# Feed-forward, decay-gated causal attention and second feed-forward over eight sequences

A Trainium2 kernel in Tile, and a series of changes to it. Each change is traced through the code, then its result is given.

The kernel keeps all eight sequences in `xr` and runs `ffn_phase`, `attention_phase` and `ffn_phase` again on them, adding each result back into `xr`. Products that need more than one float32r pass are split into a high and a low part, and `mm3` adds three matmuls in PSUM. In `attention_phase`, `plan` lists small calls by slot and order, and the sorted list is issued under `tc.manual_schedule()`, so that one unit's scores overlap a later unit's preparation. `score` writes exponentials of transposed scores, and `weigh` multiplies them by `v`, whose extra column of ones gives the softmax denominator that `norm` divides by. Pools with a fixed number of slots hold the tiles, and a tile's first write waits until the readers of the slot's earlier tile are done.

## The inputs

The reference program's inputs, by name, type and shape:

~~~text
L0_attn_x: float32 [8, 512, 128]
L0_attn_Wq: float32 [128, 1024]
L0_attn_Wk: float32 [128, 1024]
L0_attn_Wv: float32 [128, 1024]
L0_attn_Wproj: float32 [1024, 128]
L0_attn_q_rms_w: float32 [64]
L0_attn_k_rms_w: float32 [64]
L0_attn_omega: float32 [16]
L0_attn_u: float32 [16, 64]
L0_ffn_W1: float32 [512, 128]
L0_ffn_b1: float32 [512]
L0_ffn_W2: float32 [128, 512]
L0_ffn_b2: float32 [128]
L0_ffn_scale: float32 []
~~~

## The kernel

This version passes the check below.

~~~python
from contextlib import ExitStack
import concourse.bass as bass
import concourse.tile as tile
from concourse import mybir
from concourse.masks import make_identity
from concourse._compat import with_exitstack
F32 = mybir.dt.float32
F32R = mybir.dt.float32r
F16 = mybir.dt.float16
AF = mybir.ActivationFunctionType
ALU = mybir.AluOpType
AX = mybir.AxisListType
PSUM = bass.MemoryType.PSUM
@with_exitstack
def kernel_body(
    ctx: ExitStack,
    tc: tile.TileContext,
    x: bass.AP,
    wq: bass.AP,
    wk: bass.AP,
    wv: bass.AP,
    wproj: bass.AP,
    q_rms_w: bass.AP,
    k_rms_w: bass.AP,
    omega: bass.AP,
    u: bass.AP,
    w1: bass.AP,
    b1: bass.AP,
    w2: bass.AP,
    b2: bass.AP,
    scale: bass.AP,
    out: bass.AP,
):
    nc = tc.nc
    B, T, C = x.shape
    H, D = u.shape
    P = 128
    NT = T // P
    HG = 4
    NG = H // HG
    GW = HG * D
    HID = w1.shape[0]
    NHC = HID // P
    EPS = 1e-5
    AUG = 256.0
    GMAX = 255.0
    const = ctx.enter_context(tc.tile_pool(name="const", bufs=1))
    ident = const.tile([P, P], F32, name="ident")
    make_identity(nc, ident)
    nhalf = const.tile([P, 8], F32, name="nhalf")
    nc.vector.memset(nhalf, -0.5)
    phalf = const.tile([P, H], F32, name="phalf")
    nc.vector.memset(phalf, 0.5)
    xr = const.tile([P, B * NT, C], F32, name="xr")
    for b in range(B):
        nc.sync.dma_start(
            xr[:, b * NT : (b + 1) * NT, :],
            x[b].rearrange("(t p) c -> p t c", p=P),
        )
    def layernorm(pool, b):
        mv = pool.tile([P, NT, 2], F32, name="mv")
        for t in range(NT):
            st = pool.tile([P, 6], F32, name="st")
            nc.vector.bn_stats(st, xr[:, b * NT + t, :])
            nc.vector.bn_aggr(mv[:, t, :], st)
        rstd = pool.tile([P, NT], F32, name="rstd")
        nc.gpsimd.tensor_scalar(rstd, mv[:, :, 1], EPS, None, ALU.add)
        nc.gpsimd.tensor_tensor(rstd, rstd, nhalf[:, :NT], ALU.pow)
        xn = pool.tile([P, NT, C], F32, name="xn")
        for t in range(NT):
            nc.vector.tensor_scalar(
                xn[:, t, :], xr[:, b * NT + t, :], mv[:, t, 0:1], rstd[:, t : t + 1],
                ALU.subtract, ALU.mult,
            )
        return xn
    def transpose_split(pool, ps_pool, ps_tag, xn):
        pt = ps_pool.tile([P, NT, P], F32, tag=ps_tag, name="pt")
        for t in range(NT):
            nc.tensor.transpose(pt[:, t, :], xn[:, t, :], ident)
        ptf = pt.rearrange("p t c -> p (t c)")
        hi = pool.tile([P, T], F32R, name="xh")
        lo = pool.tile([P, T], F32R, name="xl")
        nc.scalar.copy(hi, ptf)
        nc.vector.tensor_tensor(lo, ptf, hi.bitcast(F32), ALU.subtract)
        return hi, lo
    def mm3(o, sh, sl, mh, ml, start=True, stop=True):
        nc.tensor.matmul(o, sh, mh, start=start, stop=False)
        nc.tensor.matmul(o, sh, ml, start=False, stop=False)
        nc.tensor.matmul(o, sl, mh, start=False, stop=stop)
    def residual(pool, ps_pool, ps_tag, b, ot):
        pt = ps_pool.tile([P, NT, P], F32, tag=ps_tag, name="pr")
        for t in range(NT):
            nc.tensor.transpose(pt[:, t, :], ot[:, t * P : (t + 1) * P], ident)
        nc.vector.tensor_tensor(
            xr[:, b * NT : (b + 1) * NT, :], pt, xr[:, b * NT : (b + 1) * NT, :], ALU.add
        )
    w1t = const.tile([P, HID], F32, name="w1t")
    w2t = const.tile([P, HID], F32, name="w2t")
    b1c = const.tile([P, NHC], F32, name="b1c")
    b2h = const.tile([P, 1], F32, name="b2h")
    scl = const.tile([P, 1], F32, name="scl")
    emask = const.tile([4, 4, P], F32, name="emask")
    with tc.tile_pool(name="wload", bufs=1) as wl, tc.tile_pool(
        name="wps", bufs=2, space=PSUM
    ) as wps:
        w1s = wl.tile([P, NHC, C], F32, name="w1s")
        nc.sync.dma_start(w1s, w1.rearrange("(k p) c -> p k c", p=P))
        w2s = wl.tile([P, HID], F32, name="w2s")
        nc.sync.dma_start(w2s, w2)
        with nc.allow_non_contiguous_dma(reason="bias columns"):
            nc.gpsimd.dma_start(b1c, b1.rearrange("(k p) -> p k", p=P))
            nc.gpsimd.dma_start(b2h, b2.rearrange("(p o) -> p o", o=1))
        nc.gpsimd.dma_start(scl, scale.partition_broadcast(P))
        nc.vector.tensor_scalar(b2h, b2h, 0.5, None, ALU.mult)
        pw1 = wps.tile([P, HID], F32, name="pw")
        for k in range(NHC):
            nc.tensor.transpose(pw1[:, k * P : (k + 1) * P], w1s[:, k, :], ident)
        nc.scalar.copy(w1t, pw1)
        pw2 = wps.tile([P, HID], F32, name="pw")
        for k in range(NHC):
            nc.tensor.transpose(
                pw2[:, k * P : (k + 1) * P], w2s[:, k * P : (k + 1) * P], ident
            )
        nc.scalar.copy(w2t, pw2)
    nc.gpsimd.memset(emask, 1.0)
    nc.gpsimd.affine_select(
        emask, emask, pattern=[[1, 4], [0, P]], base=0, channel_multiplier=-1,
        compare_op=ALU.is_equal, fill=0.0,
    )
    wqkh = const.tile([P, NG, 2, GW], F32R, name="wqkh")
    wqkl = const.tile([P, NG, 2, GW], F32R, name="wqkl")
    GV = GW + HG
    wvh = const.tile([P, NG, GV], F32R, name="wvh")
    wvl = const.tile([P, NG, GV], F32R, name="wvl")
    wph = const.tile([P, H // 2, C], F32R, name="wph")
    wpl = const.tile([P, H // 2, C], F32R, name="wpl")
    kw = const.tile([P, D], F32, name="kw")
    om = const.tile([P, H], F32, name="om")
    def attn_weights():
        with tc.tile_pool(name="aload", bufs=1) as wl:
            for n, src in ((0, wq), (1, wk)):
                s = wl.tile([P, NG, GW], F32, tag="ws", name="ws", bufs=2)
                nc.sync.dma_start(s, src.rearrange("c (g n) -> c g n", g=NG))
                nc.scalar.copy(wqkh[:, :, n, :], s)
                nc.vector.tensor_tensor(
                    wqkl[:, :, n, :], s, wqkh[:, :, n, :].bitcast(F32), ALU.subtract
                )
                if n == 1:
                    ub = wl.tile([P, H, D], F32, name="ub")
                    nc.gpsimd.dma_start(ub, u.partition_broadcast(P))
                    wqb = wl.tile([P, D], F32, name="wqb")
                    wkb = wl.tile([P, D], F32, name="wkb")
                    nc.gpsimd.dma_start(wqb, q_rms_w.partition_broadcast(P))
                    nc.gpsimd.dma_start(wkb, k_rms_w.partition_broadcast(P))
                    nc.vector.scalar_tensor_tensor(kw, wqb, 0.125, wkb, ALU.mult, ALU.mult)
                    usq = wl.tile([P, H, D], F32, name="usq")
                    nc.scalar.activation(usq, ub, AF.Square)
                    un = wl.tile([P, H], F32, name="un")
                    nc.vector.tensor_reduce(un, usq, AX.X, ALU.add)
                    nc.gpsimd.tensor_tensor(un, un, phalf, ALU.pow)
                    nc.gpsimd.tensor_scalar(un, un, 1e-6, None, ALU.max)
                    ur = wl.tile([P, H], F32, name="ur")
                    nc.vector.reciprocal(ur, un)
                    nc.vector.tensor_scalar(ur, ur, 0.125, None, ALU.mult)
                    nc.vector.tensor_tensor(
                        ub, ub, ur[:, :, None].to_broadcast([P, H, D]), ALU.mult
                    )
                    nc.vector.tensor_tensor(
                        ub, ub, wkb[:, None, :].to_broadcast([P, H, D]), ALU.mult
                    )
                    sv = s.rearrange("p g (h d) -> p (g h) d", d=D)
                    nc.vector.tensor_tensor(ub, ub, sv, ALU.mult)
                    gc = wl.tile([P, H], F32, name="gc")
                    nc.vector.tensor_reduce(gc, ub, AX.X, ALU.add)
                    gcv = gc.rearrange("p (g h) -> p g h", h=HG)
                    nc.vector.tensor_copy(wvh[:, :, GW:], gcv)
                    nc.vector.tensor_tensor(
                        wvl[:, :, GW:], gcv, wvh[:, :, GW:].bitcast(F32), ALU.subtract
                    )
            s = wl.tile([P, NG, GW], F32, tag="ws", name="ws", bufs=2)
            nc.sync.dma_start(s, wv.rearrange("c (g n) -> c g n", g=NG))
            nc.scalar.copy(wvh[:, :, :GW], s)
            nc.vector.tensor_tensor(
                wvl[:, :, :GW], s, wvh[:, :, :GW].bitcast(F32), ALU.subtract
            )
            sp = wl.tile([P, H // 2, C], F32, tag="ws", name="ws", bufs=2)
            nc.sync.dma_start(sp, wproj.rearrange("(k p) c -> p k c", p=P))
            nc.scalar.copy(wph, sp)
            nc.vector.tensor_tensor(wpl, sp, wph.bitcast(F32), ALU.subtract)
            ob = wl.tile([P, H], F32, name="ob")
            nc.gpsimd.dma_start(ob, omega.partition_broadcast(P))
            oa = wl.tile([P, H], F32, name="oa")
            nc.vector.scalar_tensor_tensor(oa, ob, -1.0, ob, ALU.mult, ALU.min)
            nc.scalar.activation(oa, oa, AF.Exp)
            nc.scalar.activation(oa, oa, AF.Ln, bias=1.0)
            nc.vector.scalar_tensor_tensor(om, ob, 0.0, oa, ALU.max, ALU.add)
            for h in range(H):
                nc.gpsimd.tensor_scalar(
                    om[:, h : h + 1], om[:, h : h + 1], 2.0 ** (-0.5 * (h + 1)), None, ALU.mult
                )
    def ffn_phase(last):
        with ExitStack() as c2:
            pool = c2.enter_context(tc.tile_pool(name="ffn", bufs=2))
            ps = c2.enter_context(tc.tile_pool(name="fps", bufs=2, space=PSUM))
            for b in range(B):
                xn = layernorm(pool, b)
                lt = pool.tile([4, 4, C], F32, name="lt")
                for n, r0 in enumerate((1, 2, 9, 10)):
                    nc.sync.dma_start(lt[:, n, :], xn[r0 : r0 + 7 : 2, 0, :])
                e1 = pool.tile([4, 4, P], F32, name="e1")
                nc.gpsimd.tensor_tensor(
                    e1, lt[:, 0:1, :].to_broadcast([4, 4, P]), emask, ALU.mult
                )
                e2 = pool.tile([4, 4, 4, 32], F32, name="e2")
                nc.gpsimd.tensor_tensor(
                    e2,
                    lt[:, 2, :].rearrange("q (r c) -> q c r", c=4)[:, :, None, :]
                    .to_broadcast([4, 4, 4, 32]),
                    emask[:, :, 0:32][:, None, :, :].to_broadcast([4, 4, 4, 32]),
                    ALU.mult,
                )
                eff = []
                for n, (ee, wt) in enumerate(
                    ((e1.rearrange("q a b -> q (a b)"), w1t),
                     (e2.rearrange("q a b c -> q (a b c)"), w2t))
                ):
                    pe = ps.tile([P, HID], F32, tag="lora", name="pe")
                    nc.tensor.matmul(pe, lt[:, 1 + 2 * n, :], ee, start=True, stop=True)
                    we = pool.tile([P, HID], F32, name=f"we{n}")
                    nc.vector.scalar_tensor_tensor(we, pe, scl, wt, ALU.mult, ALU.add)
                    weh = pool.tile([P, HID], F32R, name=f"weh{n}")
                    wel = pool.tile([P, HID], F32R, name=f"wel{n}")
                    nc.scalar.copy(weh, we)
                    nc.gpsimd.tensor_tensor(wel, we, weh.bitcast(F32), ALU.subtract)
                    eff.append((weh, wel))
                (w1h, w1l), (w2h, w2l) = eff
                xh, xl = transpose_split(pool, ps, "tp", xn)
                po = ps.tile([P, T], F32, tag="po", name="po")
                gs = []
                for k in range(NHC):
                    ph = ps.tile([P, T], F32, tag="ph", name="ph")
                    ks = slice(k * P, (k + 1) * P)
                    mm3(ph, w1h[:, ks], w1l[:, ks], xh, xl)
                    g = pool.tile([P, T], F32, name="g")
                    nc.scalar.activation(g, ph, AF.Gelu, bias=b1c[:, k : k + 1])
                    gh = pool.tile([P, T], F32R, name="gh", bufs=4)
                    gl = pool.tile([P, T], F32R, name="gl", bufs=4)
                    nc.vector.tensor_copy(gh, g)
                    nc.vector.tensor_tensor(gl, g, gh.bitcast(F32), ALU.subtract)
                    gs.append((gh, gl))
                for k in range(NHC):
                    ks = slice(k * P, (k + 1) * P)
                    gh, gl = gs[k]
                    mm3(po, w2h[:, ks], w2l[:, ks], gh, gl, start=(k == 0), stop=(k == NHC - 1))
                ot = pool.tile([P, T], F32, name="ot")
                nc.scalar.activation(ot, po, AF.Identity, bias=b2h, scale=0.5)
                residual(pool, ps, "tp", b, ot)
                if last:
                    nc.sync.dma_start(
                        out[b].rearrange("(t p) c -> p t c", p=P),
                        xr[:, b * NT : (b + 1) * NT, :],
                    )
    def attention_phase():
        with ExitStack() as c2:
            keep = c2.enter_context(tc.tile_pool(name="akeep", bufs=1))
            pool = c2.enter_context(tc.tile_pool(name="attn", bufs=2))
            psq = c2.enter_context(tc.tile_pool(name="psq", bufs=3, space=PSUM))
            pss = c2.enter_context(tc.tile_pool(name="pss", bufs=2, space=PSUM))
            psa = c2.enter_context(tc.tile_pool(name="psa", bufs=2, space=PSUM))
            psp = c2.enter_context(tc.tile_pool(name="psp", bufs=1, space=PSUM))
            NS = 2 * HG
            W1 = NS * 2 * D
            TW = 2 * W1
            NF = 2
            m0 = 2 * NT + 2
            SB = 16
            NM = P // SB - 1
            class Stack:
                def __init__(self, n):
                    flat = keep.tile([P, NT * (TW + 2)], F16, name=f"flat{n}")
                    nc.vector.memset(flat, 0.0)
                    self.buf = flat[:, : NT * TW].rearrange("p (t x) -> p t x", t=NT)
                    reg2 = self.buf[:, :, W1:].rearrange(
                        "p t (n s d) -> p t n s d", n=NS, s=2
                    )
                    self.aug, self.hi2 = reg2[:, :, :, 0, :], reg2[:, :, :, 1, :]
                    diag = flat.rearrange("p (t x) -> p t x", t=NT)
                    self.diag = diag[:, :, W1 + HG * 2 * D : TW].rearrange(
                        "p t (n s) -> p t n s", n=HG
                    )
                def lo1(self, t):
                    pitch = W1 // 2 + D
                    w = self.buf[:, t, : 2 * pitch].rearrange("p (a x) -> p a x", a=2)
                    w = w[:, :, : W1 // 2].rearrange("p a (n x) -> p a n x", n=HG)
                    return w[:, :, :, :D]
                def hi1(self, t):
                    q = self.buf[:, t, : W1 // 2].rearrange("p (n x) -> p n x", n=HG)
                    k = self.buf[:, t, W1 // 2 : W1].rearrange("p (n x) -> p n x", n=HG)
                    return q[:, :, D:], k[:, :, :D]
            irow = keep.tile([P, NT, NT], F32, name="irow")
            nc.gpsimd.iota(
                irow, pattern=[[P, NT], [-P, NT]], base=0, channel_multiplier=1,
                allow_small_or_imprecise_dtypes=True,
            )
            prow = keep.tile([P, 1], F32, name="prow")
            nc.gpsimd.iota(
                prow, pattern=[[0, 1]], base=0, channel_multiplier=1,
                allow_small_or_imprecise_dtypes=True,
            )
            vm = keep.tile([P, 3, NM], F32, name="vm")
            nc.gpsimd.iota(
                vm[:, 0, :], pattern=[[-SB, NM]], base=-SB, channel_multiplier=1,
                allow_small_or_imprecise_dtypes=True,
            )
            nc.vector.tensor_scalar(vm[:, 1, :], vm[:, 0, :], 0.0, -30000.0, ALU.is_ge, ALU.mult)
            nc.vector.tensor_scalar(vm[:, 2, :], vm[:, 0, :], float(SB), None, ALU.is_lt)
            nc.vector.tensor_tensor(vm[:, 2, :], vm[:, 2, :], vm[:, 1, :], ALU.mult)
            nc.vector.tensor_scalar(vm[:, 1, :], vm[:, 0, :], 0.0, None, ALU.is_lt)
            stacks = []
            for f in range(NF):
                sk = Stack(f)
                stacks.append(sk)
                for n in range(HG):
                    for half in range(2):
                        nc.vector.tensor_scalar(
                            sk.aug[:, :, n, half : 2 * NT : 2], irow, 0.0, 1.0 / AUG,
                            ALU.max, ALU.mult,
                        )
                    nc.vector.memset(sk.aug[:, :, n, 2 * NT : 2 * NT + 2], 1.0)
                for t in range(NT):
                    for a in range(2):
                        nc.vector.tensor_copy(
                            sk.aug[:, t, a * HG : (a + 1) * HG, m0 + t * NM : m0 + (t + 1) * NM],
                            vm[:, 1 + a, :][:, None, :].to_broadcast([P, HG, NM]),
                        )
            rall = keep.tile([P, B * H, NT], F32, name="rall")
            gall = keep.tile([P, B * NG, NT, HG], F32, name="gall")
            tc.keep_in_program_order(
                nc.scalar.preload_act_table_set("natural_log_exp_and_others")
            )
            plan = []
            def at(slot, order, fn, *args):
                plan.append((slot, order, len(plan), fn, args))
            xhl = {}
            U = {}
            pj = {}
            def ln_a(b):
                xhl[b] = layernorm(pool, b)
            def ln_b(b):
                xhl[b] = transpose_split(pool, psq, "q", xhl[b])
            def prep_pq(n, b, g, t):
                if t == 0:
                    U[n] = dict(
                        stk=pool.tile([P, NT, 2 * NS, P], F16, name="stk"),
                        v=pool.tile([P, NT, HG, D + 1], F32, name="v", bufs=3),
                        lg=pool.tile([P, NT, HG], F32, name="lg", bufs=3),
                    )
                    nc.gpsimd.memset(U[n]["v"][:, :, :, D : D + 1], 1.0)
                xh, xl = xhl[b]
                tsl = slice(t * P, (t + 1) * P)
                pq = psq.tile([P, NS, D], F32, tag="q", name="pq")
                mm3(
                    pq.rearrange("p n d -> p (n d)"), xh[:, tsl], xl[:, tsl],
                    wqkh[:, g].rearrange("p a n -> p (a n)"),
                    wqkl[:, g].rearrange("p a n -> p (a n)"),
                )
                sq = pool.tile([P, NS, D], F32, name="sq")
                nc.scalar.activation(sq, pq, AF.Square, scale=0.125)
                ss = pool.tile([P, NS], F32, name="ss")
                nc.vector.tensor_reduce(ss, sq, AX.X, ALU.add)
                nc.vector.tensor_scalar(ss, ss, EPS, None, ALU.add)
                r = pool.tile([P, NS], F32, name="r", bufs=3)
                nc.gpsimd.tensor_tensor(r, ss, nhalf[:, :NS], ALU.pow)
                U[n][t] = pq
                U[n][('r', t)] = r
            def prep_pv(n, b, g, t):
                xh, xl = xhl[b]
                tsl = slice(t * P, (t + 1) * P)
                pv = psq.tile([P, GV], F32, tag="q", name="pv")
                mm3(pv, xh[:, tsl], xl[:, tsl], wvh[:, g], wvl[:, g])
                nc.scalar.copy(
                    U[n]["v"][:, t, :, :D], pv[:, :GW].rearrange("p (h d) -> p h d", d=D)
                )
                nc.vector.tensor_tensor(
                    U[n]["lg"][:, t, :], pv[:, GW:], U[n][('r', t)][:, HG:], ALU.mult
                )
            def prep_qk(n, t):
                pq, r = U[n][t], U[n][('r', t)]
                qk = pool.tile([P, NS, D], F32, name="qk")
                nc.vector.tensor_tensor(
                    qk, pq, r[:, :, None].to_broadcast([P, NS, D]), ALU.mult
                )
                nc.gpsimd.tensor_tensor(
                    qk[:, HG:, :], qk[:, HG:, :],
                    kw[:, None, :].to_broadcast([P, HG, D]), ALU.mult,
                )
                U[n][t] = qk
            def prep_split(n, t):
                qk = U[n].pop(t)
                sk = stacks[n % NF]
                h2 = sk.hi2[:, t]
                nc.scalar.copy(h2, qk)
                hv = h2.rearrange("p (a n) d -> p a n d", a=2)
                nc.vector.tensor_tensor(
                    sk.lo1(t), qk.rearrange("p (a n) d -> p a n d", a=2), hv, ALU.subtract
                )
                for a, o in enumerate(sk.hi1(t)):
                    nc.vector.tensor_copy(o, hv[:, a])
            def gate_a(n):
                lg = U[n]["lg"]
                la = pool.tile([P, NT, HG], F32, name="la")
                nc.vector.scalar_tensor_tensor(la, lg, -1.0, lg, ALU.mult, ALU.min)
                nc.scalar.activation(la, la, AF.Exp)
                nc.scalar.activation(la, la, AF.Ln, bias=1.0)
                U[n]["la"] = la
            def gate_b(n, b, g):
                lg, la = U[n]["lg"], U[n]["la"]
                sk = stacks[n % NF]
                nc.vector.scalar_tensor_tensor(la, lg, 0.0, la, ALU.max, ALU.add)
                ga = gall[:, b * NG + g]
                nc.vector.tensor_tensor(
                    ga, la,
                    om[:, g * HG : (g + 1) * HG][:, None, :].to_broadcast([P, NT, HG]),
                    ALU.mult,
                )
                gm = pool.tile([P, NT, HG], F32, name="gm")
                nc.vector.tensor_scalar(gm, ga, GMAX, -AUG, ALU.min, ALU.mult)
                pg = pool.tile([P, NT, HG], F32, name="pg")
                nc.vector.tensor_scalar(pg, gm, prow, -1.0 / AUG, ALU.mult, ALU.mult)
                ko = sk.aug[:, :, HG:, :]
                nc.vector.tensor_copy(sk.diag[:, :, :, 0], gm)
                nc.vector.tensor_copy(ko[:, :, :, 2 * NT], pg)
                nc.vector.tensor_tensor(
                    sk.diag[:, :, :, 1], gm, sk.diag[:, :, :, 0], ALU.subtract
                )
                nc.vector.tensor_tensor(
                    ko[:, :, :, 2 * NT + 1], pg, ko[:, :, :, 2 * NT], ALU.subtract
                )
            def trans(n, t):
                nc.sync.dma_start_transpose(U[n]["stk"][:, t], stacks[n % NF].buf[:, t, :])
            def units(pr):
                hA, hB = 2 * pr, 2 * pr + 1
                return [
                    ((hA, 0, 0),),
                    ((hA, 1, 0), (hA, 3, 3)),
                    ((hA, 2, 0), (hB, 2, 2)),
                    ((hB, 0, 0),),
                    ((hB, 1, 0), (hB, 3, 3)),
                ]
            def score(n, pr, j):
                stk = U[n]["stk"]
                un = units(pr)[j]
                sc = pss.tile([P, NT, P], F32, tag="s", name="sc")
                pt = pool.tile([P, NT, P], F32, name="prob", bufs=5)
                for h, c, o in un:
                    for i in range(2):
                        nc.tensor.matmul(
                            sc[:, o : o + NT - c, :], stk[:, c, i * NS + HG + h, :],
                            stk[:, c:, i * NS + h, :], start=(i == 0), stop=(i == 1),
                        )
                nc.scalar.activation(pt, sc, AF.Exp)
                if len(un) == 1:
                    dg = pt[:, 0, :]
                    pat = [[1, P]]
                else:
                    dg = pt[:, 0 : un[1][2] + 1 : un[1][2], :]
                    pat = [[0, 2], [1, P]]
                nc.gpsimd.affine_select(
                    dg, dg, pattern=pat, base=0, channel_multiplier=-1,
                    compare_op=ALU.is_ge, fill=0.0,
                )
                U[n][("p", pr, j)] = pt
            ends = {}
            for j, un in enumerate(units(0)):
                for h, c, _ in un:
                    for t in range(c, NT):
                        ends.setdefault(h, [(j, c, t), None])[1] = (j, c, t)
            def weigh(n, pr, j):
                pt = U[n].pop(("p", pr, j))
                v = U[n]["v"]
                for h, c, o in units(pr)[j]:
                    if ("av", h) not in U[n]:
                        U[n][("av", h)] = psa.tile([P, NT, D + 1], F32, tag="a", name="av")
                    av = U[n][("av", h)]
                    for t in range(c, NT):
                        first, final = ends[h % 2]
                        nc.tensor.matmul(
                            av[:, t, :], pt[:, o + t - c, :], v[:, c, h, :],
                            start=(first == (j, c, t)), stop=(final == (j, c, t)),
                            skip_group_check=True,
                        )
            def norm(n, b, g, h):
                av = U[n].pop(("av", h))
                if h % 2 == 0:
                    U[n]["yn"] = pool.tile([P, NT, 2, D], F32, name="yn")
                rr = rall[:, b * H + g * HG + h, :]
                nc.vector.reciprocal(rr, av[:, :, D])
                nc.vector.tensor_tensor(
                    U[n]["yn"][:, :, h % 2, :], av[:, :, :D],
                    rr[:, :, None].to_broadcast([P, NT, D]), ALU.mult,
                )
            def ytr(n):
                yn = U[n]["yn"]
                py = psq.tile([P, NT, P], F32, tag="q", name="py")
                for t in range(NT):
                    nc.tensor.transpose(
                        py[:, t, :], yn[:, t].rearrange("p a d -> p (a d)"), ident
                    )
                pyf = py.rearrange("p t c -> p (t c)")
                yh = pool.tile([P, T], F32R, name="yh")
                yl = pool.tile([P, T], F32R, name="yl")
                nc.scalar.copy(yh, pyf)
                nc.vector.tensor_tensor(yl, pyf, yh.bitcast(F32), ALU.subtract)
                U[n]["y"] = (yh, yl)
            def proj(n, b, g, pr):
                yh, yl = U[n]["y"]
                k = g * (HG // 2) + pr
                if k == 0:
                    pj[b] = psp.tile([P, T], F32, tag="j", name="pj")
                mm3(pj[b], wph[:, k, :], wpl[:, k, :], yh, yl,
                    start=(k == 0), stop=(k == H // 2 - 1))
            def out_a(b):
                ot = pool.tile([P, T], F32, name="ot")
                nc.scalar.copy(ot, pj.pop(b))
                pj[b] = ot
            def out_b(b):
                residual(pool, psq, "q", b, pj.pop(b))
            us = [(b, g) for b in range(B) for g in range(NG)]
            S = 10
            LEAD = 20
            LAG = 2
            for n, (b, g) in enumerate(us):
                s0 = n * S
                p0 = s0 - LEAD
                if g == 0:
                    at(p0 - 4, 5, ln_a, b)
                    at(p0 - 2, 5, ln_b, b)
                for t in range(NT):
                    pt = p0 + (5 * t) // 2
                    at(pt, 3, prep_pq, n, b, g, t)
                    at(pt + 2, 3.2, prep_pv, n, b, g, t)
                    at(pt + 2, 3.1, prep_qk, n, t)
                    at(pt + 3, 3.3, prep_split, n, t)
                at(p0 + 10, 4, gate_a, n)
                at(p0 + 11, 4, gate_b, n, b, g)
                for t in range(NT):
                    at(p0 + 11, 5, trans, n, t)
                for pr in range(HG // 2):
                    for j in range(5):
                        k = s0 + 5 * pr + j
                        at(k, 1, score, n, pr, j)
                        at(k + LAG, 2, weigh, n, pr, j)
                    at(s0 + 5 * pr + 2 + LAG, 2.5, norm, n, b, g, 2 * pr)
                    at(s0 + 5 * pr + 4 + LAG, 2.5, norm, n, b, g, 2 * pr + 1)
                    at(s0 + 5 * pr + 5 + LAG, 2.6, ytr, n)
                    at(s0 + 5 * pr + 6 + LAG, 2.7, proj, n, b, g, pr)
                if g == NG - 1:
                    at(s0 + 2 * 5 + 2 + LAG, 0, out_a, b)
                    at(s0 + 2 * 5 + 3 + LAG, 2.8, out_b, b)
            with tc.manual_schedule():
                for _, _, _, fn, args in sorted(plan, key=lambda e: e[:3]):
                    fn(*args)
    ffn_phase(False)
    attn_weights()
    attention_phase()
    ffn_phase(True)
_INS = [
    "L0_attn_x", "L0_attn_Wq", "L0_attn_Wk", "L0_attn_Wv", "L0_attn_Wproj",
    "L0_attn_q_rms_w", "L0_attn_k_rms_w", "L0_attn_omega", "L0_attn_u",
    "L0_ffn_W1", "L0_ffn_b1", "L0_ffn_W2", "L0_ffn_b2", "L0_ffn_scale",
]
_OUTS = [((8, 512, 128), "float32")]
def kernel(**inputs):
    import numpy as _np
    import concourse.bacc as _bacc
    import concourse.tile as _tile
    from concourse import mybir as _mybir
    from concourse.bass_utils import run_bass_kernel_spmd as _run
    nc = _bacc.Bacc("TRN2", target_bir_lowering=False, num_devices=1)
    arrays, args = {}, []
    for name in _INS:
        a = _np.ascontiguousarray(inputs[name])
        if a.ndim == 0:
            a = a.reshape(1)
        arrays[f"in_{name}_dram"] = a
        args.append(
            nc.dram_tensor(
                f"in_{name}_dram", a.shape, _mybir.dt.from_np(a.dtype), kind="ExternalInput"
            ).ap()
        )
    for i, (shape, dtype) in enumerate(_OUTS):
        dt = _mybir.dt.from_np(_np.dtype(dtype))
        args.append(nc.dram_tensor(f"out_{i}_dram", shape, dt, kind="ExternalOutput").ap())
    with _tile.TileContext(nc) as tc:
        kernel_body(tc, *args)
    r = _run(nc, [arrays], core_ids=[0])
    got = tuple(r.results[0][f"out_{i}_dram"] for i in range(len(_OUTS)))
    return got[0]
~~~

## The check

Each version is built for the chip and then run in the instruction-level simulator with its race detector on. The run must end, and the outputs must be finite and agree with the reference within bounds. A version can fail by a data race (a PSUM bank conflict among them), a semaphore race, a deadlock, NaN or inf, wrong values, a read of memory that it has not written, or a refusal by the build. The simulator fills memory that was never written with NaN and refuses most reads of bytes that still belong to an earlier tile. Tile gives a tile its slot at its first write; tiles of one tag take their slots in the order in which the code first writes them, while other ready work may be reordered; a deadlock over slots is found when the kernel is built.

## Change 1, to the kernel above

~~~diff
--- before.py
+++ after.py
@@ -483,12 +483,13 @@
                         U[n][("av", h)] = psa.tile([P, NT, D + 1], F32, tag="a", name="av")
                     av = U[n][("av", h)]
                     for t in range(c, NT):
-                        first, final = ends[h % 2]
+                        first = c == 0
+                        lastc = c == (t if t < 2 else (2 if t == 2 else LASTC3[h % 2]))
                         nc.tensor.matmul(
                             av[:, t, :], pt[:, o + t - c, :], v[:, c, h, :],
-                            start=(first == (j, c, t)), stop=(final == (j, c, t)),
-                            skip_group_check=True,
+                            start=first, stop=lastc, skip_group_check=True,
                         )
+            LASTC3 = {0: 2, 1: 3}
             def norm(n, b, g, h):
                 av = U[n].pop(("av", h))
                 if h % 2 == 0:
~~~

The change replaces the `ends` lookup in `weigh` with flags computed from the chunk index, so `start` is set on every `c == 0` matmul and `stop` follows `LASTC3`. Two things are to be checked: whether each block `av[:, t, :]` keeps its written bits until its last chunk is added, and whether the `c == 0` matmul is the first write to `av` for both heads of `units(pr)`.

`av` is `[P, NT, D + 1]` in F32, 4 × 65 columns or 1,040 bytes, so its four blocks share one 2 KiB bank. For hA, chunk 0 issues four matmuls, and `first = c == 0` gives each of them `start`. The Trainium skill's page "PSUM — Partial Sum Buffer" states that such a matmul clears the written bits of the whole bank but not the data. After t = 3 only block 3 has its bits, so chunk 1 overwrites blocks 1 and 2. Their chunk-0 terms are lost silently.

`units(pr)` gives hB chunk 2 in j = 2 and chunk 0 in j = 3. `weigh(0, 0, 2)` thus makes the first write to head 1's `av` without `start`. Head 0's `av` awaits `norm`, so this tile takes the other `psa` slot.

`fps` had used all eight banks for 512-column tiles. Counted in code order, the second `psa` slot is the seventh bank, one of tag `ph`, whose 512-column matmuls left every bit set. The matmul therefore adds, and so reads bytes that an `ffn_phase` tile still owns. The simulator refuses that read; a chip would add stale data.

Verdict: it reads memory that it has not written, or goes out of bounds.

Result: the version read memory that it had not written, or went out of bounds.

~~~text
RuntimeError: Attempt to read data for psum tensor av_1551 (id: 101) accessed memory that's potentially conflicting with
  - ph_1014 (line 241, id: 72)
~~~

## Change 2, to the kernel above

~~~diff
--- before.py
+++ after.py
@@ -264,9 +264,10 @@
         with ExitStack() as c2:
             keep = c2.enter_context(tc.tile_pool(name="akeep", bufs=1))
             pool = c2.enter_context(tc.tile_pool(name="attn", bufs=2))
-            psq = c2.enter_context(tc.tile_pool(name="psq", bufs=3, space=PSUM))
+            psq = c2.enter_context(tc.tile_pool(name="psq", bufs=2, space=PSUM))
             pss = c2.enter_context(tc.tile_pool(name="pss", bufs=2, space=PSUM))
             psa = c2.enter_context(tc.tile_pool(name="psa", bufs=2, space=PSUM))
+            psm = c2.enter_context(tc.tile_pool(name="psm", bufs=1, space=PSUM))
             psp = c2.enter_context(tc.tile_pool(name="psp", bufs=1, space=PSUM))
             NS = 2 * HG
             W1 = NS * 2 * D
@@ -347,7 +348,7 @@
             def ln_a(b):
                 xhl[b] = layernorm(pool, b)
             def ln_b(b):
-                xhl[b] = transpose_split(pool, psq, "q", xhl[b])
+                xhl[b] = transpose_split(pool, psm, "m", xhl[b])
             def prep_pq(n, b, g, t):
                 if t == 0:
                     U[n] = dict(
@@ -376,7 +377,7 @@
             def prep_pv(n, b, g, t):
                 xh, xl = xhl[b]
                 tsl = slice(t * P, (t + 1) * P)
-                pv = psq.tile([P, GV], F32, tag="q", name="pv")
+                pv = psm.tile([P, GV], F32, tag="m", name="pv")
                 mm3(pv, xh[:, tsl], xl[:, tsl], wvh[:, g], wvl[:, g])
                 nc.scalar.copy(
                     U[n]["v"][:, t, :, :D], pv[:, :GW].rearrange("p (h d) -> p h d", d=D)
@@ -471,10 +472,10 @@
                 )
                 U[n][("p", pr, j)] = pt
             ends = {}
-            for j, un in enumerate(units(0)):
+            for un in units(0):
                 for h, c, _ in un:
                     for t in range(c, NT):
-                        ends.setdefault(h, [(j, c, t), None])[1] = (j, c, t)
+                        ends[(h, t)] = (ends.get((h, t), (c, c))[0], c)
             def weigh(n, pr, j):
                 pt = U[n].pop(("p", pr, j))
                 v = U[n]["v"]
@@ -483,11 +484,10 @@
                         U[n][("av", h)] = psa.tile([P, NT, D + 1], F32, tag="a", name="av")
                     av = U[n][("av", h)]
                     for t in range(c, NT):
-                        first, final = ends[h % 2]
+                        c0, c1 = ends[(h % 2, t)]
                         nc.tensor.matmul(
                             av[:, t, :], pt[:, o + t - c, :], v[:, c, h, :],
-                            start=(first == (j, c, t)), stop=(final == (j, c, t)),
-                            skip_group_check=True,
+                            start=(c == c0), stop=(c == c1), skip_group_check=True,
                         )
             def norm(n, b, g, h):
                 av = U[n].pop(("av", h))
@@ -501,7 +501,7 @@
                 )
             def ytr(n):
                 yn = U[n]["yn"]
-                py = psq.tile([P, NT, P], F32, tag="q", name="py")
+                py = psm.tile([P, NT, P], F32, tag="m", name="py")
                 for t in range(NT):
                     nc.tensor.transpose(
                         py[:, t, :], yn[:, t].rearrange("p a d -> p (a d)"), ident
@@ -524,7 +524,7 @@
                 nc.scalar.copy(ot, pj.pop(b))
                 pj[b] = ot
             def out_b(b):
-                residual(pool, psq, "q", b, pj.pop(b))
+                residual(pool, psm, "m", b, pj.pop(b))
             us = [(b, g) for b in range(B) for g in range(NG)]
             S = 10
             LEAD = 20
~~~

The change cuts `psq` to two slots, moves `pv`, `py` and the transposes of `ln_b` and `out_b` to a one-slot pool `psm`, and keys `ends` by head and block. Two things are to be checked: whether each `start` in `weigh` leaves intact the accumulation of the other blocks of `av`, and whether `psq` and `psm` always free a slot before the next tile's first write.

`av` holds 4 × 65 F32 columns, 1,040 bytes of one 2 KiB bank. The new `ends` gives hA's blocks c0 = 0, so chunk 0 issues four matmuls with `start`. By the Trainium skill's page "PSUM — Partial Sum Buffer", each clears the written bits of the whole bank, and a later matmul without `start` overwrites where the bit is clear. After t = 3 only block 3's bits remain. Chunk 1 then overwrites blocks 1 and 2, which lose chunk 0. For hB the order is 2, 0, 1, 3: the starts of chunk 0 on blocks 0 and 1 clear the bits of blocks 2 and 3, and chunk 0 overwrites their chunk-2 terms.

`prep_pq` runs at p0 + 0, 2, 5, 7 and `prep_qk` at p0 + 2, 4, 7, 9, so at most two `pq` are live in `psq`. Every tag `m` tile is read within the call that writes it, so one slot serves. The pools take 2 + 2 + 2 + 1 + 1 = 8 banks.

Every slot is granted and every read is of written bytes. The lost chunks leave both numerator and denominator of `norm`, so it divides short sums and the outputs are wrong.

Verdict: it gives wrong values.

Result: the version gave wrong values.

~~~text
output 0 (8, 512, 128): relative error 9.089e-02 (under 2e-2 is asked for); farthest at (6, 128, 42): 0.023829657584428787 for 0.9643656015396118
~~~

## Change 3, to the kernel above

~~~diff
--- before.py
+++ after.py
@@ -471,10 +471,10 @@
                 )
                 U[n][("p", pr, j)] = pt
             ends = {}
-            for j, un in enumerate(units(0)):
+            for un in units(0):
                 for h, c, _ in un:
                     for t in range(c, NT):
-                        ends.setdefault(h, [(j, c, t), None])[1] = (j, c, t)
+                        ends[(h, t)] = (ends.get((h, t), (c, c))[0], c)
             def weigh(n, pr, j):
                 pt = U[n].pop(("p", pr, j))
                 v = U[n]["v"]
@@ -483,11 +483,10 @@
                         U[n][("av", h)] = psa.tile([P, NT, D + 1], F32, tag="a", name="av")
                     av = U[n][("av", h)]
                     for t in range(c, NT):
-                        first, final = ends[h % 2]
+                        c0, c1 = ends[(h % 2, t)]
                         nc.tensor.matmul(
                             av[:, t, :], pt[:, o + t - c, :], v[:, c, h, :],
-                            start=(first == (j, c, t)), stop=(final == (j, c, t)),
-                            skip_group_check=True,
+                            start=(c == c0), stop=(c == c1), skip_group_check=True,
                         )
             def norm(n, b, g, h):
                 av = U[n].pop(("av", h))
~~~

The change keys `ends` by head and query block, so that `weigh` sets `start` and `stop` once for each block `av[:, t, :]` instead of once for each `av` tile. Two things are to be checked: whether a `start` on one block leaves the written bits of the other blocks of `av` as their sums need them, and whether `ends` records each block's chunks in issue order.

One `av` tile is 4 × 65 F32 columns, 1,040 bytes, so blocks 0 to 3 lie in one 2 KiB bank. For hA every block has c0 = 0, and chunk 0 sets `start` at t = 0, 1, 2 and 3. The Trainium skill's page "PSUM — Partial Sum Buffer" says that a matmul with this flag clears the bits of its entire bank on the quadrants it writes, and that one without it overwrites where the bit is clear. After t = 3 only block 3's bits are set. Chunk 1 therefore overwrites blocks 1 and 2, and chunk 0 is gone from both.

The loop over `units(0)` meets hA's chunks as 0, 1, 3, 2 and hB's as 2, 0, 1, 3, the order in which `weigh` issues them. It records (2, 1) for hB's block 2 and (2, 3) for block 3, so the record itself is right. Yet chunk 0's starts on hB's blocks 0 and 1 clear the bits of blocks 2 and 3, whose chunk-2 sums are then overwritten.

Column D loses the same terms, so `norm` divides by a finite but short sum. The first query of hA's block 1 keeps only its own key, and the output is wrong.

Verdict: it gives wrong values.

Result: the version gave wrong values.

~~~text
output 0 (8, 512, 128): relative error 9.089e-02 (under 2e-2 is asked for); farthest at (6, 128, 42): 0.023829657584428787 for 0.9643657207489014
~~~

## Change 4, to the kernel above

~~~diff
--- before.py
+++ after.py
@@ -264,9 +264,10 @@
         with ExitStack() as c2:
             keep = c2.enter_context(tc.tile_pool(name="akeep", bufs=1))
             pool = c2.enter_context(tc.tile_pool(name="attn", bufs=2))
-            psq = c2.enter_context(tc.tile_pool(name="psq", bufs=3, space=PSUM))
+            psq = c2.enter_context(tc.tile_pool(name="psq", bufs=2, space=PSUM))
             pss = c2.enter_context(tc.tile_pool(name="pss", bufs=2, space=PSUM))
             psa = c2.enter_context(tc.tile_pool(name="psa", bufs=2, space=PSUM))
+            psm = c2.enter_context(tc.tile_pool(name="psm", bufs=1, space=PSUM))
             psp = c2.enter_context(tc.tile_pool(name="psp", bufs=1, space=PSUM))
             NS = 2 * HG
             W1 = NS * 2 * D
@@ -347,7 +348,7 @@
             def ln_a(b):
                 xhl[b] = layernorm(pool, b)
             def ln_b(b):
-                xhl[b] = transpose_split(pool, psq, "q", xhl[b])
+                xhl[b] = transpose_split(pool, psm, "m", xhl[b])
             def prep_pq(n, b, g, t):
                 if t == 0:
                     U[n] = dict(
@@ -371,21 +372,20 @@
                 nc.vector.tensor_scalar(ss, ss, EPS, None, ALU.add)
                 r = pool.tile([P, NS], F32, name="r", bufs=3)
                 nc.gpsimd.tensor_tensor(r, ss, nhalf[:, :NS], ALU.pow)
-                U[n][t] = pq
-                U[n][('r', t)] = r
+                U[n][t] = (pq, r)
             def prep_pv(n, b, g, t):
                 xh, xl = xhl[b]
                 tsl = slice(t * P, (t + 1) * P)
-                pv = psq.tile([P, GV], F32, tag="q", name="pv")
+                pv = psm.tile([P, GV], F32, tag="m", name="pv")
                 mm3(pv, xh[:, tsl], xl[:, tsl], wvh[:, g], wvl[:, g])
                 nc.scalar.copy(
                     U[n]["v"][:, t, :, :D], pv[:, :GW].rearrange("p (h d) -> p h d", d=D)
                 )
                 nc.vector.tensor_tensor(
-                    U[n]["lg"][:, t, :], pv[:, GW:], U[n][('r', t)][:, HG:], ALU.mult
+                    U[n]["lg"][:, t, :], pv[:, GW:], U[n][t][1][:, HG:], ALU.mult
                 )
             def prep_qk(n, t):
-                pq, r = U[n][t], U[n][('r', t)]
+                pq, r = U[n][t]
                 qk = pool.tile([P, NS, D], F32, name="qk")
                 nc.vector.tensor_tensor(
                     qk, pq, r[:, :, None].to_broadcast([P, NS, D]), ALU.mult
@@ -470,25 +470,22 @@
                     compare_op=ALU.is_ge, fill=0.0,
                 )
                 U[n][("p", pr, j)] = pt
-            ends = {}
-            for j, un in enumerate(units(0)):
-                for h, c, _ in un:
-                    for t in range(c, NT):
-                        ends.setdefault(h, [(j, c, t), None])[1] = (j, c, t)
+            last = {0: 0, 1: 1, 2: 2, 3: 1}
             def weigh(n, pr, j):
                 pt = U[n].pop(("p", pr, j))
                 v = U[n]["v"]
                 for h, c, o in units(pr)[j]:
-                    if ("av", h) not in U[n]:
+                    if c == 0:
                         U[n][("av", h)] = psa.tile([P, NT, D + 1], F32, tag="a", name="av")
                     av = U[n][("av", h)]
                     for t in range(c, NT):
-                        first, final = ends[h % 2]
+                        first = c == 0
+                        lastc = c == (t if t < 2 else (2 if t == 2 else LASTC3[h % 2]))
                         nc.tensor.matmul(
                             av[:, t, :], pt[:, o + t - c, :], v[:, c, h, :],
-                            start=(first == (j, c, t)), stop=(final == (j, c, t)),
-                            skip_group_check=True,
+                            start=first, stop=lastc, skip_group_check=True,
                         )
+            LASTC3 = {0: 2, 1: 3}
             def norm(n, b, g, h):
                 av = U[n].pop(("av", h))
                 if h % 2 == 0:
@@ -501,7 +498,7 @@
                 )
             def ytr(n):
                 yn = U[n]["yn"]
-                py = psq.tile([P, NT, P], F32, tag="q", name="py")
+                py = psm.tile([P, NT, P], F32, tag="m", name="py")
                 for t in range(NT):
                     nc.tensor.transpose(
                         py[:, t, :], yn[:, t].rearrange("p a d -> p (a d)"), ident
@@ -524,7 +521,7 @@
                 nc.scalar.copy(ot, pj.pop(b))
                 pj[b] = ot
             def out_b(b):
-                residual(pool, psq, "q", b, pj.pop(b))
+                residual(pool, psm, "m", b, pj.pop(b))
             us = [(b, g) for b in range(B) for g in range(NG)]
             S = 10
             LEAD = 20
~~~

The change adds a one-slot `psm`, shrinks `psq`, stores `pq` and `r` as one pair in `U[n][t]`, and replaces `ends` by tests on `c` for creating and flagging `av`. Two things are to be checked: whether `U[n][t]` still holds the pair when `prep_pv` reads it, and whether chunk 0 is the first that `weigh` handles for every head.

`prep_pq` stores the pair `(pq, r)` in `U[n][t]` at slot `pt`. At `pt + 2` the plan holds `prep_qk` with order 3.1 and `prep_pv` with order 3.2, and the plan is sorted by slot and then order. `prep_qk` unpacks the pair and ends with `U[n][t] = qk`, a tile of `[P, NS, D]`. `prep_pv` then evaluates `U[n][t][1][:, HG:]`. On `qk` the index 1 picks one partition and leaves an `[NS, D]` view, so the operand's leading dimension is NS = 8. The other operand, `pv[:, GW:]`, has 128 partitions. The `tensor_tensor` into `lg` is given mismatched partition counts and cannot be built.

`units(pr)` lists `(hB, 2, 2)` in j = 2 and `(hB, 0, 0)` in j = 3, so chunk 0 is not the first for hB. With `if c == 0:` no `("av", 1)` would exist when `weigh(0, 0, 2)` looks it up, which is a second fault.

That call stands at slot 4, while `prep_pv` for n = 0, t = 0 stands at slot −20 + 2 = −18. The build therefore stops in `prep_pv`.

Verdict: the build refuses it.

Result: the version was refused by the build.

~~~text
AssertionError: tensor_tensor partition size mismatch: AP[0] has 128 partitions, AP[2] has 8 partitions
  line 592, in kernel: kernel_body(tc, *args)
  line 562, in kernel_body: attention_phase()
  line 559, in attention_phase: fn(*args)
  line 384, in prep_pv: nc.vector.tensor_tensor(
~~~

## Change 5, to the kernel above

~~~diff
--- before.py
+++ after.py
@@ -264,9 +264,10 @@
         with ExitStack() as c2:
             keep = c2.enter_context(tc.tile_pool(name="akeep", bufs=1))
             pool = c2.enter_context(tc.tile_pool(name="attn", bufs=2))
-            psq = c2.enter_context(tc.tile_pool(name="psq", bufs=3, space=PSUM))
+            psq = c2.enter_context(tc.tile_pool(name="psq", bufs=2, space=PSUM))
             pss = c2.enter_context(tc.tile_pool(name="pss", bufs=2, space=PSUM))
             psa = c2.enter_context(tc.tile_pool(name="psa", bufs=2, space=PSUM))
+            psm = c2.enter_context(tc.tile_pool(name="psm", bufs=1, space=PSUM))
             psp = c2.enter_context(tc.tile_pool(name="psp", bufs=1, space=PSUM))
             NS = 2 * HG
             W1 = NS * 2 * D
@@ -347,7 +348,7 @@
             def ln_a(b):
                 xhl[b] = layernorm(pool, b)
             def ln_b(b):
-                xhl[b] = transpose_split(pool, psq, "q", xhl[b])
+                xhl[b] = transpose_split(pool, psm, "m", xhl[b])
             def prep_pq(n, b, g, t):
                 if t == 0:
                     U[n] = dict(
@@ -376,7 +377,7 @@
             def prep_pv(n, b, g, t):
                 xh, xl = xhl[b]
                 tsl = slice(t * P, (t + 1) * P)
-                pv = psq.tile([P, GV], F32, tag="q", name="pv")
+                pv = psm.tile([P, GV], F32, tag="m", name="pv")
                 mm3(pv, xh[:, tsl], xl[:, tsl], wvh[:, g], wvl[:, g])
                 nc.scalar.copy(
                     U[n]["v"][:, t, :, :D], pv[:, :GW].rearrange("p (h d) -> p h d", d=D)
@@ -501,7 +502,7 @@
                 )
             def ytr(n):
                 yn = U[n]["yn"]
-                py = psq.tile([P, NT, P], F32, tag="q", name="py")
+                py = psm.tile([P, NT, P], F32, tag="m", name="py")
                 for t in range(NT):
                     nc.tensor.transpose(
                         py[:, t, :], yn[:, t].rearrange("p a d -> p (a d)"), ident
@@ -524,7 +525,7 @@
                 nc.scalar.copy(ot, pj.pop(b))
                 pj[b] = ot
             def out_b(b):
-                residual(pool, psq, "q", b, pj.pop(b))
+                residual(pool, psm, "m", b, pj.pop(b))
             us = [(b, g) for b in range(B) for g in range(NG)]
             S = 10
             LEAD = 20
~~~

The change reduces `psq` to two slots for `pq` alone and gives `pv`, `py` and the transposes of `ln_b` and `out_b` one shared slot in a new pool `psm`. Two things are to be checked: whether at most two `pq` tiles are live between `prep_pq` and `prep_qk`, and whether each tag `m` tile's readers are issued before the next one's first write.

`pt = p0 + (5 * t) // 2` puts the four `prep_pq` calls of a unit at p0 + 0, 2, 5 and 7, and `prep_qk`, the last reader of `pq`, at p0 + 2, 4, 7 and 9. The next unit begins at p0 + 10. At p0 + 2 and p0 + 7 a `prep_pq` of order 3 comes just ahead of the previous tile's `prep_qk` of order 3.1, which makes two live tiles. At p0 + 5 and p0 + 10 the earlier ones have been read. Two slots are enough, and no first write needs a reader that is still to be issued.

Each tag `m` tile lives inside one call. `prep_pv` follows `mm3` with `nc.scalar.copy` and a `tensor_tensor`. `ytr` and `transpose_split` follow their transposes with a copy and a subtract, and `residual` with one add. The plan runs one call after another, so the next first write waits only for reads already issued.

The largest of these tiles is 512 F32 columns, one bank, and the pools take 2 + 2 + 2 + 1 + 1 = 8 banks.

Verdict: it passes the check.

Result: the version passed the check.

## Change 6, to the kernel above

~~~diff
--- before.py
+++ after.py
@@ -264,9 +264,10 @@
         with ExitStack() as c2:
             keep = c2.enter_context(tc.tile_pool(name="akeep", bufs=1))
             pool = c2.enter_context(tc.tile_pool(name="attn", bufs=2))
-            psq = c2.enter_context(tc.tile_pool(name="psq", bufs=3, space=PSUM))
+            psq = c2.enter_context(tc.tile_pool(name="psq", bufs=2, space=PSUM))
             pss = c2.enter_context(tc.tile_pool(name="pss", bufs=2, space=PSUM))
             psa = c2.enter_context(tc.tile_pool(name="psa", bufs=2, space=PSUM))
+            psm = c2.enter_context(tc.tile_pool(name="psm", bufs=1, space=PSUM))
             psp = c2.enter_context(tc.tile_pool(name="psp", bufs=1, space=PSUM))
             NS = 2 * HG
             W1 = NS * 2 * D
@@ -376,7 +377,7 @@
             def prep_pv(n, b, g, t):
                 xh, xl = xhl[b]
                 tsl = slice(t * P, (t + 1) * P)
-                pv = psq.tile([P, GV], F32, tag="q", name="pv")
+                pv = psm.tile([P, GV], F32, tag="m", name="pv")
                 mm3(pv, xh[:, tsl], xl[:, tsl], wvh[:, g], wvl[:, g])
                 nc.scalar.copy(
                     U[n]["v"][:, t, :, :D], pv[:, :GW].rearrange("p (h d) -> p h d", d=D)
~~~

The change reduces `psq` from three slots to two and moves only `pv` to a new one-slot pool `psm`, leaving `pq`, `py` and the transposes of `ln_b` and `out_b` under tag `q`. Two things are to be checked: whether two slots suffice for every tag `q` tile live between `prep_pq` and `prep_qk`, and whether both reads of `pv` finish before `psm` takes the next `pv`.

p0 is a multiple of 10. `prep_pq` runs at p0 + 0, 2, 5, 7 and `prep_qk` at p0 + 2, 4, 7, 9, so two `pq` are live only between orders 3 and 3.1 of slots p0 + 2 and p0 + 7. The other tag `q` tiles are written and read within one call. `ytr` falls on slots ending in 2 and 7 at order 2.6, with at most one `pq` live. `ln_b` falls on slots ending in 8 at order 5, again with at most one. `out_b` falls on slots ending in 5 at order 2.8, with none. Each finds the second slot free, and its readers are issued before the next `prep_pq` claims that slot. The demand never exceeds two.

`pv` is written by `mm3` and read by `nc.scalar.copy` and by the `tensor_tensor` into `lg`, all in one `prep_pv` call. The second read also needs `r`, which `prep_pq` issued two or more slots earlier. The next `prep_pv` comes two or three slots later, so its `mm3` waits for reads that stand ahead of it. One slot suffices, and the eight banks are exactly shared out.

Verdict: it passes the check.

Result: the version passed the check.

## Change 7, on top of change 5

~~~diff
--- before.py
+++ after.py
@@ -502,7 +502,7 @@
                 )
             def ytr(n):
                 yn = U[n]["yn"]
-                py = psm.tile([P, NT, P], F32, tag="m", name="py")
+                py = psq.tile([P, NT, P], F32, tag="q", name="py")
                 for t in range(NT):
                     nc.tensor.transpose(
                         py[:, t, :], yn[:, t].rearrange("p a d -> p (a d)"), ident
~~~

The change moves the `py` tile of `ytr` from the one-slot pool `psm` back to the two-slot pool `psq`, under the tag that `pq` uses. Two things are to be checked: whether `py` and the next `pq` can each obtain a slot while an earlier `pq` awaits `prep_qk`, and whether the tiles left in `psm` free its slot before each next first write.

`ytr` is planned at `s0 + 5 * pr + 5 + LAG`, which gives slots ending in 7 and 2, at order 2.6. `prep_pq` falls on slots ending in 0, 2, 5 and 7 at order 3, and `prep_qk` on those ending in 2, 4, 7 and 9 at order 3.1. When `ytr` runs, at most one `pq` is live, the one from the slot ending in 0 or 5. `py` takes the other slot. Its readers, `nc.scalar.copy(yh, pyf)` and the subtract into `yl`, are issued in the same call. `prep_pq` at order 3 then takes the slot that `py` leaves, and `prep_qk` releases the older `pq`. No write waits for a reader behind it in the plan, and two slots cover the peak.

`psm` still holds `pv`, the `pt` of `ln_b` and the `pr` of `out_b`. `prep_pv` issues both reads of `pv` after `mm3`. `transpose_split` issues a copy and a subtract after its four transposes. `residual` issues one add after its own. Since calls run singly in plan order, the slot's readers always precede its next first write.

Verdict: it passes the check.

Result: the version passed the check.

## Change 8, on top of change 5

~~~diff
--- before.py
+++ after.py
@@ -484,12 +484,13 @@
                         U[n][("av", h)] = psa.tile([P, NT, D + 1], F32, tag="a", name="av")
                     av = U[n][("av", h)]
                     for t in range(c, NT):
-                        first, final = ends[h % 2]
+                        first = c == 0
+                        lastc = c == (t if t < 2 else (2 if t == 2 else LASTC3[h % 2]))
                         nc.tensor.matmul(
                             av[:, t, :], pt[:, o + t - c, :], v[:, c, h, :],
-                            start=(first == (j, c, t)), stop=(final == (j, c, t)),
-                            skip_group_check=True,
+                            start=first, stop=lastc, skip_group_check=True,
                         )
+            LASTC3 = {0: 2, 1: 3}
             def norm(n, b, g, h):
                 av = U[n].pop(("av", h))
                 if h % 2 == 0:
~~~

The change stops `weigh` from reading `ends` and sets `start` on every matmul with `c == 0` and `stop` by block and `LASTC3`, while `av` is still created at its first use. Two things are to be checked: whether contributions written to `av` before chunk 0 of a head survive its `start`, and whether successive starts in one `av` bank preserve the accumulation of earlier blocks.

`units(pr)` lists `(hB, 2, 2)` in j = 2 and `(hB, 0, 0)` in j = 3. `weigh(0, 0, 2)` creates head 1's `av` and writes block 2 with c = 2, so `first` is false and the matmul carries no `start`. Head 0's `av` is still live, because its `norm` has order 2.5 in that slot and `weigh` has order 2. The new tile therefore takes the other `psa` bank. `ffn_phase(False)` had spread the tags `lora`, `tp`, `po` and `ph`, two banks each, over all eight. Counted in code order, the two `psa` banks are the fifth and sixth, those of `po`, whose 512-column matmuls left every bit set. A matmul without `start` adds where the bit is set, so this one reads bytes that an `ffn_phase` tile still owns. The simulator refuses the read. On a chip stale sums would be added, and chunk 0's later starts would overwrite blocks 2 and 3, chunk 2 included.

The four starts of hA's chunk 0 share one bank of 1,040 used bytes, and each clears the whole bank's bits. Chunk 1 then overwrites blocks 1 and 2. That second fault is issued earlier but touches only `av`'s own bytes, so no read is refused there.

Verdict: it reads memory that it has not written, or goes out of bounds.

Result: the version read memory that it had not written, or went out of bounds.

~~~text
RuntimeError: Attempt to read data for psum tensor av_1554 (id: 101) accessed memory that's potentially conflicting with
  - po_993 (line 238, id: 69)
~~~
